# A change to a kernel

A Trainium2 kernel in raw Bass. Each change is traced through the code before it is run; then its result is given, and at the end why.

## The inputs

From the reference program:

~~~python
kernel_name = 'mk_decoder_preln_d1_seqx_r4_7cb0f6'
~~~

The reference program's inputs, by name, type and shape:

~~~text
x: float32 [2, 1024, 256]
ctx_768: float32 [2, 77, 192]
L0_attn_Wq: float32 [256, 256]
L0_attn_bq: float32 [256]
L0_attn_Wk: float32 [256, 256]
L0_attn_bk: float32 [256]
L0_attn_Wv: float32 [256, 256]
L0_attn_bv: float32 [256]
L0_attn_Wo: float32 [256, 256]
L0_attn_bo: float32 [256]
L0_attn_Wrf: float32 [1, 16, 16, 64]
L0_xattn_Wq: float32 [256, 256]
L0_xattn_bq: float32 [256]
L0_xattn_Wk: float32 [192, 256]
L0_xattn_bk: float32 [256]
L0_xattn_Wv: float32 [192, 256]
L0_xattn_bv: float32 [256]
L0_xattn_Wo: float32 [256, 256]
L0_xattn_bo: float32 [256]
L0_ffn_w_q: float32 [256, 512]
L0_ffn_w_k: float32 [256, 512]
L0_ffn_w_gate: float32 [256, 64]
L0_ffn_value_experts: float32 [8, 8, 256, 64]
L0_ffn_output_experts: float32 [8, 8, 64, 256]
~~~

## The kernel

This version passes the check below. Parts that the changes do not touch are left out, as marked.

~~~python
import concourse.bass as bass
from concourse import mybir
from contextlib import ExitStack
def decoder_layer(nc: bass.Bass, d, out: bass.AP):
    fp32 = mybir.dt.float32
    fp32r = mybir.dt.float32r
    bf16 = mybir.dt.bfloat16
    u32 = mybir.dt.uint32
    ALU = mybir.AluOpType
    ACT = mybir.ActivationFunctionType
    AX = mybir.AxisListType
    ACROSS_MAX = bass.bass_isa.ReduceOp.max
    P = 128
    B, S, D = d["x"].shape
    TT = S // P
    CH = 512
    NC = S // CH
    TC = CH // P
    DA = D // P
    HALF = P // 2
    H1, HD1, NF = 16, 16, 64
    V1W = HD1 + 1
    PAIRS1 = H1 // 2
    WIN = 3 * 2 * V1W
    EPS_LN = 1e-5
    H2, HD2 = 8, 32
    DCP, SKV = d["ctxT"].shape[0], d["ctxT"].shape[2] // B
    V2W = HD2 + 1
    K2 = H2 * SKV
    K2C = -(-K2 // P)
    K2L = K2 - (K2C - 1) * P
    FIRST2 = [c * P // SKV for c in range(K2C)]
    HEADS2 = [(min((c + 1) * P, K2) - 1) // SKV + 1 - FIRST2[c] for c in range(K2C)]
    WIDE2 = max(HEADS2) * V2W
    SCALE2 = float(HD2) ** -0.5
    H3, HD3, E3 = 8, 64, 8
    PAIRS3 = H3 // 2
    SCALE3 = float(HD3) ** -0.5
    HK = H3 * HD3
    G = H3 * E3
    BLOCKS = [(c, j) for c in range(NC) for j in range(TC * (c + 1))]
    NB = len(BLOCKS)
    NEP = E3 * PAIRS3
    RING = 4
    LAG = 2
    SLOTS = 2
    AHEAD = 3
    ctx = ExitStack()
    with ctx:
        def sb(name, shape, dt=fp32):
            return ctx.enter_context(nc.sbuf_tensor(name, shape, dt))
        X = sb("X", [P, B, TT, D])
        WkT, WqT, WvT, WoT = (sb(n, [P, DA, D]) for n in ("WkT", "WqT", "WvT", "WoT"))
        W0 = sb("W0", [P, DA, H1 // DA * NF])
        W2q, W2o = sb("W2q", [P, DA, D]), sb("W2o", [P, DA, D])
        Wg = sb("Wg", [P, DA, 96])
        expert = sb("expert", [P, 4 * D])
        expert_hi, expert_lo = (sb(n, [P, SLOTS, 4 * D], fp32r) for n in ("expert_hi", "expert_lo"))
        W3_hi, W3_lo = (sb(n, [P, 2, DA, HK], fp32r) for n in ("W3_hi", "W3_lo"))
        wide_hi, wide_lo = (sb(n, [P, DA, S], fp32r) for n in ("wide_hi", "wide_lo"))
        cols = sb("cols", [P, 8])
        rows = sb("rows", [P, 3, D])
        const = sb("const", [P, 2 * P + 96 + G + E3])
        ident = const[:, 0:P]
        eps_blk = const[:, P:2 * P]
        head_of = const[:, 2 * P:2 * P + 96]
        pick_f = const[:, 2 * P + 96:2 * P + 96 + G]
        iota_e = const[:, 2 * P + 96 + G:]
        ident_b = sb("ident_b", [P, P], bf16)
        neg = sb("neg", [P, 2, P], bf16)
        kblk = sb("kblk", [P, B, DA, 4 * SKV])
        vblk = sb("vblk", [P, B, K2C, WIDE2])
        xT = sb("xT", [P, DA, S])
        xn = sb("xn", [P, 2, D])
        st = sb("st", [P, 2, 6])
        mv = sb("mv", [P, 2, 2])
        ve = sb("ve", [P, 2, 1])
        minus_half = sb("minus_half", [P, 1])
        rstd = sb("rstd", [P, 2, 1])
        top = sb("top", [P, 2, H1])
        rc = sb("rc", [P, 2, H1])
        N1_at = lambda k: min(max(0, k - 1), PAIRS1 - 3) * 2 * V1W
        REGION = 15960
        region = sb("region", [P, REGION])
        at = [0]
        def view(words):
            v = region[:, at[0]:at[0] + words]
            at[0] += words
            assert at[0] <= REGION, at
            return v
        W2k = view(2 * D)[0:DCP].rearrange("p (i n) -> p i n", i=2)
        W2v = view(2 * D)[0:DCP].rearrange("p (i n) -> p i n", i=2)
        ctxT = view(2 * B * SKV)[0:DCP].rearrange("p (i n) -> p i n", i=2)
        v2 = expert[0:SKV, 0:B * H2 * V2W].rearrange("p (b h w) -> p b h w", b=B, h=H2)
        bv2 = view(D)
        neg_f = view(2 * P).rearrange("p (i s) -> p i s", i=2)
        at[0] = 0
        E1 = view(TT * H1 * NF).rearrange("p (t n) -> p t n", t=TT)
        kqT = view(DA * S).rearrange("p (a s) -> p a s", a=DA)
        phi_all = view(2 * H1 * NF)
        phi = phi_all.rearrange("p (i n) -> p i n", i=2)
        kk = phi_all.rearrange("p (a s) -> p a s", a=DA)
        V1_all = view((TT - 1) * H1 * V1W + (PAIRS1 - 1) * 2 * V1W + WIN)
        V1 = V1_all[:, 0:TT * H1 * V1W].rearrange("p (t h w) -> p t h w", t=TT, h=H1)
        mk_all = view(TT * H1)
        mk = mk_all.rearrange("p (t h) -> p t h", t=TT)
        ak_all = view(TT * H1)
        ak = ak_all.rearrange("p (t h) -> p t h", t=TT)
        ak_top = view(H1)
        k_max = view(H1)
        N1w = view(PAIRS1 * WIN).rearrange("p (k w) -> p k w", k=PAIRS1)
        at[0] = 5 * 1024
        cx = view(2 * D).rearrange("p (i n) -> p i n", i=2)
        cxT = view(2 * DA * P).rearrange("p (i a s) -> p i a s", i=2, a=DA)
        phT = view(2 * H1 * NF).rearrange("p (i n) -> p i n", i=2)
        at[0] = 0
        V3 = view(TT * PAIRS3 * 3 * HD3).rearrange("p (t a k) -> p t a k", t=TT, a=PAIRS3)
        V3_heads = V3.rearrange("p t a (i k) -> p t a i k", i=3)[:, :, :, 0:3:2, :]
        V3_ones = V3[:, :, :, HD3:2 * HD3]
        oT = view(PAIRS3 * S).rearrange("p (a s) -> p a s", a=PAIRS3)
        shared = at[0]
        PT = view(RING * CH).rearrange("p (n s) -> p n s", n=RING)
        after = at[0]
        at[0] = shared
        g3, gw, one = (view(TT * G).rearrange("p (t h e) -> p t h e", t=TT, h=H3) for _ in range(3))
        gidx = view(TT * H3).rearrange("p (t h) -> p t h", t=TT)
        at[0] = after
        raw = view(2 * S).rearrange("p (i s) -> p i s", i=2)
        MO = 4
        mo = raw.rearrange("p i (k s) -> p (i k) s", s=CH)
        mo_hi, mo_lo = (v.rearrange("p a (k s) -> p (a k) s", s=CH) for v in (wide_hi[:, :, :], wide_lo[:, :, :]))
        hot = view(TT * G).rearrange("p (t h e) -> p t h e", t=TT, h=H3)
        gtop = view(TT * H3).rearrange("p (t h) -> p t h", t=TT)
        mx = view(2 * NB).rearrange("p (i n) -> p i n", i=2)
        rden = view(S)
        kst, kx, qq, qx = ([sb(f"{n}{i}", [P, S], fp32r) for i in range(2)]
                           for n in ("kst", "kx", "qq", "qx"))
        picks = lambda e: (kst[0], kst[1], qq[0], qq[1])[e // 2][:, e % 2 * HK:(e % 2 + 1) * HK]
        gT = sb("gT", [P, S], fp32r)
        ps = ctx.enter_context(nc.psum_tensor("ps", [P, 8, CH], fp32))
        PER = dict(
            var_ready=3 * TT, rstd_ready=3 * TT, xn_ready=3 * TT, xnT_ps=3 * TT, xT_ready=3 * TT, bias_added=2 * TT,
            k_ps=2 * NC, k_sb=2 * NC, q_ps=2 * NC, q_sb=2 * NC, v_ps=TT, v_sb=TT, kk_sb=1, kk_ps=1,
            fk_ps=TT, fk_sub=TT, e_ready=TT, ak_top_ready=1, k_max_ready=1, ak_ready=1, w_ready=1, wv_ready=1,
            n_ps=2, n_blk=2 * PAIRS1, za_ps=1, n_ready=3,
            f_ps=2 * TT, f_sub=2 * TT, f_exp=2 * TT, fT_ps=2 * TT, fT_sb=2 * TT,
            num_ps=2 * TT, cx_ready=2 * TT, cxT_ps=2 * TT, cxT_sb=2 * TT, y_ps=2 * TT,
            q2_ps=2 * NC, q2_sb=2 * NC,
            gate_ps=NC, gate_exp=NC, g_ready=NC, gT_ps=1, gT_a=1, gT_v=1,
            val_ps=TT * E3, val_a=TT, val_v=TT * (E3 - 1), v3_ready=TT + 1, picks_ready=E3,
            qk_ps=PAIRS3 * 2 * NC, qk_sb=PAIRS3 * 2 * NC, qq_ready=2 * H3, kst_ready=2 * H3, qx_ready=H3, kx_ready=H3, o_sb=2 * H3 * NC,
            s_ps=H3 * NB, s_max=H3 * NB, tile_max=H3, mxT_ps=H3, m_row=H3,
            st_ps=H3 * NB, pt_ready=H3 * NB, av_used=H3 * NB, oT_ready=PAIRS3 * NC - 1 + TC,
            mask_ps=NC * NEP, mo_ready=NC * NEP, mo_hi_ready=NC * NEP, mo_lo_ready=NC * NEP,
            x_lo=TT, windows_clear=1, piece_hi=2 * E3, piece_lo=2 * E3, mo_used=NC * NEP, out_ready=TC,
        )
        sem = {n: ctx.enter_context(nc.semaphore(n)) for n in PER}
        single = ("const_in", "cols_in", "rows_in", "kv_in", "x_first", "x_second", "x_next", "w_a", "w_b", "w_c", "v2_placed", "stored",
                  "cleared", "w3_hi", "w3_lo", "blocks_clear", "casts", "c2k_ps", "c2v_ps", "c2k_sb", "c2v_sb", "dve_step")
        const_in, cols_in, rows_in, kv_in, x_first, x_second, x_next, w_a, w_b, w_c, v2_placed, stored, \
            cleared, w3_hi, w3_lo, blocks_clear, casts, c2k_ps, c2v_ps, c2k_sb, c2v_sb, dve_step = (
                ctx.enter_context(nc.semaphore(n)) for n in single)
        expert_in = ctx.enter_context(nc.semaphore("expert_in"))
        block = ctx.enter_context(nc.Block())
        def until(eng, name, b, k):
            if b * PER[name] + k > 0:
                eng.wait_ge(sem[name], b * PER[name] + k)
        SETUP = 7
        LOADS_KV, LOADS_A, LOADS_B = 5, 4, 4
        N1_RUNS = [(0, 1, 0), (1, PAIRS1 - 1, 2 * V1W), (PAIRS1 - 1, PAIRS1, 4 * V1W)]
        PIECES = 2 * E3
        V2_RUNS = [(h, max(h * SKV, c * P), min((h + 1) * SKV, (c + 1) * P), c)
                   for c in range(K2C) for h in range(FIRST2[c], FIRST2[c] + HEADS2[c])]
        NEXT_PIECE_AT = {(q - E3 - 1) * PAIRS3 * NC + 2: q for q in range(E3 + SLOTS, PIECES)}
        QUERIES_AT = {3: (0,), 4: (1,), 7: (2, 3)}
        OFFSET = (0, 10)
        VALUES_AT = OFFSET[1] + TT + 1
        LAST = VALUES_AT + TT
        GATES_AT, GATE_BANK = (VALUES_AT + 1, VALUES_AT + 4), (6, 5)
        SCORES = [(t, c) for t in range(TT) for c in range(t // TC + 1)]
        SCORES_AT = {3: (0, 1, 2), 4: (3, 4), 5: (5, 6), 6: (7, 8), 7: (9, 10), 8: (11,)}
        MAX_ROW_AT, MASKS_AT = 9, 9
        PROJECT_AT = (3, 5, 7, 10)
        SUM_BANK = (3, 7)
        MAX_BANKS = 3
        max_bank = lambda h, m: ((4, 5, 7) if h == 0 else (0, 1, 2))[m % MAX_BANKS]
        PROJECT_FIRST, SCORES_FIRST = 4 * TT, 5 * TT + 4
        ENDS = [sum(TC * (k + 1) for k in range(c + 1)) for c in range(NC)]
        def due(s, lag):
            return [(a, s - OFFSET[a] - lag) for a in range(2) if 0 <= s - OFFSET[a] - lag < TT]
        def piece_used(eng, b, q):
            if q < E3:
                until(eng, "val_ps", b, (q + 1) * TT)
            else:
                until(eng, "mo_used", b, (q - E3 + 1) * PAIRS3 * NC)
        @block.sync
        def _(sp):
            xv = d["x"].rearrange("b (t p) e -> b p t e", p=P)
            ov = out.rearrange("b (t p) e -> b p t e", p=P)
            sp.dma_start(X[:, 0, 0:TC, :], xv[0, :, 0:TC, :]).then_inc(x_first, 16)
            sp.dma_start(const[:, :], d["const"]).then_inc(const_in, 16)
            sp.dma_start(X[:, 0, TC:TT, :], xv[0, :, TC:TT, :]).then_inc(x_second, 16)
            sp.dma_start(rows[:, :, :], d["rows"]).then_inc(rows_in, 16)
            for w, n in ((W2k, "W2k"), (W2v, "W2v"), (ctxT, "ctxT"), (bv2, "bv2"), (neg_f, "neg_f")):
                sp.dma_start(w, d[n]).then_inc(kv_in, 16)
            sp.dma_start(cols[:, :], d["cols"]).then_inc(cols_in, 16)
            for w, n in ((WkT, "WkT"), (WqT, "WqT"), (WvT, "WvT"), (W0, "W0")):
                sp.dma_start(w[:, :, :], d[n]).then_inc(w_a, 16)
            for w, n in ((WoT, "WoT"), (W2q, "W2q"), (W2o, "W2o"), (Wg, "Wg")):
                sp.dma_start(w[:, :, :], d[n]).then_inc(w_b, 16)
            sp.dma_start(X[:, 1, :, :], xv[1]).then_inc(x_next, 16)
            sp.wait_ge(blocks_clear, 2)
            sp.wait_ge(c2v_sb, B)
            for bb in range(B):
                for h, r0, r1, c in V2_RUNS:
                    w0 = (h - FIRST2[c]) * V2W
                    sp.dma_start(vblk[r0 - c * P:r1 - c * P, bb, c, w0:w0 + V2W],
                                 v2[r0 - h * SKV:r1 - h * SKV, bb, h, :]).then_inc(v2_placed, 16)
            sp.wait_ge(v2_placed, 16 * B * len(V2_RUNS))
            sp.dma_start(expert[:, :], d["W3q"]).then_inc(w_c, 16)
            sp.wait_ge(w3_lo, 1)
            sp.dma_start(expert[:, :], d["W3k"]).then_inc(w_c, 16)
            sp.wait_ge(w3_lo, 2)
            for b in range(B):
                for q in range(PIECES):
                    g = b * PIECES + q
                    until(sp, "piece_lo", 0, g)
                    sp.dma_start(expert[:, :],
                                 d["value_experts" if q < E3 else "output_experts"][:, q % E3, :]
                                 ).then_inc(expert_in, 16)
                for i in range(TC):
                    until(sp, "out_ready", b, i + 1)
                    sp.dma_start(ov[b, :, 2 * i:2 * i + 2, :], X[:, b, 2 * i:2 * i + 2, :]).then_inc(stored, 16)
            sp.wait_ge(stored, B * TC * 16)
        @block.gpsimd
        def _(pool):
            cleared_so_far = [0]
            def clear(what, value):
                pool.memset(what, value).then_inc(cleared, 1)
                cleared_so_far[0] += 1
                pool.wait_ge(cleared, cleared_so_far[0])
            clear(minus_half[:, :], -0.5)
            def piece_low(b, q):
                g = b * PIECES + q
                until(pool, "piece_hi", b, q + 1)
                pool.tensor_tensor(expert_lo[:, g % SLOTS, :], expert[:, :],
                                   expert_hi[:, g % SLOTS, :].bitcast(fp32), ALU.subtract
                                   ).then_inc(sem["piece_lo"], 1)
                until(pool, "piece_lo", b, q + 1)
            def queries_low(b, h):
                i, own = h % 2, HALF * (h % 2)
                until(pool, "qq_ready", b, 2 * h + 1)
                if h >= 2:
                    until(pool, "st_ps", b, (h - 1) * NB)
                pool.tensor_tensor(qx[i][own:own + HALF, :], raw[own:own + HALF, 0, :],
                                   qq[i][own:own + HALF, :].bitcast(fp32), ALU.subtract
                                   ).then_inc(sem["qx_ready"], 1)
                until(pool, "qx_ready", b, h + 1)
            for b in range(B):
                def rstd_of(b, a, t):
                    until(pool, "var_ready", b, a * TT + t + 1)
                    pool.tensor_tensor(rstd[:, t % 2, :], ve[:, t % 2, :], minus_half[:, :],
                                       ALU.pow).then_inc(sem["rstd_ready"], 1)
                    until(pool, "rstd_ready", b, a * TT + t + 1)
                def add_bias(b, a, t):
                    until(pool, "xn_ready", b, a * TT + t + 1)
                    if b + a + t == 0:
                        pool.wait_ge(rows_in, 16)
                    pool.tensor_tensor(X[:, b, t, :], X[:, b, t, :], rows[:, 1 + a, :],
                                       ALU.add).then_inc(sem["bias_added"], 1)
                    until(pool, "bias_added", b, a * TT + t + 1)
                def norm_step(b, a, s):
                    if s < TT:
                        rstd_of(b, a, s)
                    if s and a < 2:
                        add_bias(b, a, s - 1)
                if b == 0:
                    for t in range(TT):
                        rstd_of(b, 0, t)
                    for t in range(TT):
                        add_bias(b, 0, t)
                    for i in range(2):
                        oth = HALF * (1 - i)
                        clear(qx[i][oth:oth + HALF, :].bitcast(fp32), 0.0)
                        clear(kx[i][oth:oth + HALF, :].bitcast(fp32), 0.0)
                        clear(kx[i][oth:oth + TT, :].bitcast(fp32), 1.0)
                until(pool, "oT_ready", b, 0)
                pool.memset(N1w, 0.0).then_inc(sem["windows_clear"], 1)
                until(pool, "windows_clear", b, 1)
                if b == 0:
                    for i in range(2):
                        pool.wait_ge(w3_hi, i + 1)
                        pool.tensor_tensor(W3_lo[:, i].rearrange("p a n -> p (a n)"), expert[:, :],
                                           W3_hi[:, i].rearrange("p a n -> p (a n)").bitcast(fp32), ALU.subtract
                                           ).then_inc(w3_lo, 1)
                        pool.wait_ge(w3_lo, i + 1)
                until(pool, "ak_top_ready", b, 1)
                pool.partition_all_reduce(k_max, ak_top, P, ACROSS_MAX).then_inc(sem["k_max_ready"], 1)
                for q in range(SLOTS):
                    piece_low(b, q)
                for a in (1, 2):
                    for s in range(TT + 1):
                        norm_step(b, a, s)
                pool.memset(V3_ones, 1.0).then_inc(sem["v3_ready"], 1)
                until(pool, "v3_ready", b, 1)
                for q in range(SLOTS, E3 + 1):
                    piece_low(b, q)
                    if q == PROJECT_FIRST // TT + 1:
                        queries_low(b, 0)
                for t in range(TT):
                    until(pool, "val_v", b, TT * (E3 - 2) + t + 1)
                    pool.tensor_tensor(V3_heads[:, t], V3_heads[:, t],
                                       gtop[:, t, :].rearrange("p (a i) -> p a i", i=2).unsqueeze(3)
                                       .broadcast_to([P, PAIRS3, 2, HD3]), ALU.mult).then_inc(sem["v3_ready"], 1)
                    until(pool, "v3_ready", b, t + 2)
                piece_low(b, E3 + 1)
                for h in range(1, H3):
                    queries_low(b, h)
                for e in range(E3):
                    until(pool, "st_ps", b, (H3 - 1 + e // 2 % 2) * NB)
                    until(pool, "picks_ready", b, e)
                    pool.tensor_copy(picks(e).rearrange("p (h k) -> p h k", h=H3),
                                     pick_f.rearrange("p (h e) -> p h e", h=H3)[:, :, e:e + 1]
                                     .broadcast_to([P, H3, HD3])).then_inc(sem["picks_ready"], 1)
                until(pool, "picks_ready", b, E3)
                for m in range(NC * NEP):
                    if m in NEXT_PIECE_AT:
                        piece_low(b, NEXT_PIECE_AT[m])
                    if b + 1 < B and m % 6 == 4 and m // 6 <= TT:
                        norm_step(b + 1, 0, m // 6)
        @block.scalar
        def _(act):
            def copy(dst, src, name):
                act.activation(dst, src, ACT.Copy).then_inc(sem[name], 1)
            def norm_evac(b, a, t):
                until(act, "xnT_ps", b, a * TT + t + 1)
                if a == 2:
                    act.activation(wide_hi[:, :, t * P:(t + 1) * P],
                                   ps[:, 7, 0:D].rearrange("p (a s) -> p a s", a=DA), ACT.Copy)
                copy(xT[:, :, t * P:(t + 1) * P],
                     ps[:, 7 if a else 3, 0:D].rearrange("p (a s) -> p a s", a=DA), "xT_ready")
            def biased(dst, n, bank, col, ready, name, b):
                c, half = n // 2, n % 2
                until(act, ready, b, n + 1)
                act.activation(dst[:, half, c * CH:(c + 1) * CH], ps[:, bank + n % 2, :], ACT.Identity,
                               bias=cols[:, col + half:col + half + 1]).then_inc(sem[name], 1)
            def piece_high(b, q):
                g = b * PIECES + q
                act.wait_ge(expert_in, 16 * (g + 1))
                if g >= SLOTS:
                    piece_used(act, (g - SLOTS) // PIECES, (g - SLOTS) % PIECES)
                copy(expert_hi[:, g % SLOTS, :], expert[:, :], "piece_hi")
            for t in range(TT):
                norm_evac(0, 0, t)
            act.wait_ge(cols_in, 16)
            act.wait_ge(blocks_clear, 2)
            act.wait_ge(c2k_ps, 1)
            for bb in range(B):
                for a in range(DA):
                    for h in range(4):
                        r = HD2 * h
                        last = act.activation(kblk[r:r + HD2, bb, a, h * SKV:(h + 1) * SKV],
                                              ps[r:r + HD2, a, bb * SKV:(bb + 1) * SKV], ACT.Identity,
                                              bias=cols[r:r + HD2, 6 + a:7 + a])
                last.then_inc(c2k_sb, 1)
            for b in range(B):
                for n in range(2 * NC):
                    biased(kqT, n, 2, 2, "k_ps", "k_sb", b)
                until(act, "k_sb", b, 2 * NC)
                act.activation(kk, kqT, ACT.Square).then_inc(sem["kk_sb"], 1)
                for t in range(TT):
                    for n in QUERIES_AT.get(t, ()):
                        biased(kqT, n, 7 - n % 2, 0, "q_ps", "q_sb", b)
                    until(act, "fk_sub", b, t + 1)
                    act.activation(E1[:, t, :], E1[:, t, :], ACT.Exp).then_inc(sem["e_ready"], 1)
                    if b == 0 and t in (1, 4):
                        i = t // 4
                        act.wait_ge(w_c, 16 * (i + 1))
                        act.activation(W3_hi[:, i].rearrange("p a n -> p (a n)"), expert[:, :], ACT.Copy
                                       ).then_inc(w3_hi, 1)
                def gates(c):
                    until(act, "gate_ps", b, c + 1)
                    act.activation(g3[:, c * TC:(c + 1) * TC].rearrange("p t h e -> p (t h e)"),
                                   ps[:, GATE_BANK[c], 0:TC * G], ACT.Exp, scale=-1.0).then_inc(sem["gate_exp"], 1)
                until(act, "ak_ready", b, 1)
                act.activation(ak_all, ak_all, ACT.Exp).then_inc(sem["w_ready"], 1)
                for s in range(LAST):
# ... lines 388 to 411 left out
                    for a, t in due(s, 6):
                        norm_evac(b, a + 1, t)
                        if a == 0 and t % TC == TC - 1:
                            for n in range(2 * (t // TC), 2 * (t // TC) + 2):
                                biased(kqT, n, 2, 4, "q2_ps", "q2_sb", b)
                    if s in GATES_AT:
                        gates(GATES_AT.index(s))
                    if 0 <= (t := s - VALUES_AT) < TT:
                        until(act, "val_ps", b, t + 1)
                        copy(V3_heads[:, t], ps[:, t % 4, :].rearrange("p (a i k) -> p a i k", i=2, k=HD3), "val_a")
                until(act, "gT_ps", b, 1)
                copy(gT[0:G, :].rearrange("p (i s) -> p i s", i=NC), ps[0:G, 4:4 + NC, :], "gT_a")
                def qk_evac(p, n):
                    i, c = n // NC, n % NC
                    until(act, "qk_ps", b, p * 2 * NC + n + 1)
                    if p and n == 0:
                        until(act, "kst_ready", b, 4 * p)
                        until(act, "qx_ready", b, 2 * p)
                        until(act, "kx_ready", b, 2 * p)
                        until(act, "qq_ready", b, 4 * p)
                    act.activation(raw[:, i, c * CH:(c + 1) * CH], ps[:, 6, :], ACT.Copy,
                                   scale=(SCALE3, 1.0)[i]).then_inc(sem["qk_sb"], 1)
                def split(h, k):
                    i, own, oth = h % 2, HALF * (h % 2), HALF * (1 - h % 2)
                    if k == 0:
                        until(act, "qk_sb", b, (h // 2 + 1) * 2 * NC)
                        if h >= 2:
                            until(act, "st_ps", b, (h - 1) * NB)
                        copy(qq[i][own:own + HALF, :], raw[own:own + HALF, 0, :], "qq_ready")
                    elif k == 1:
                        copy(qq[i][oth:oth + HALF, :], raw[own:own + HALF, 0, :], "qq_ready")
                    else:
                        copy(kx[i][own:own + HALF, :], raw[own:own + HALF, 1, :], "kx_ready")
                def masked_high(m):
                    until(act, "mo_ready", b, m + 1)
                    if m >= MO:
                        until(act, "mo_used", b, m - MO + 1)
                    copy(mo_hi[:, m % MO, :], mo[:, m % MO, :], "mo_hi_ready")
                def evacuate(h, c):
                    own, oth, cs = HALF * (h % 2), HALF * (1 - h % 2), slice(c * CH, (c + 1) * CH)
                    until(act, "av_used", b, h * NB + ENDS[c])
                    if h % 2 == 0 and h:
                        until(act, "oT_ready", b, (h // 2 - 1) * NC + c + 1)
                    copy(oT[own:own + HALF, h // 2, cs], ps[own:own + HALF, SUM_BANK[c], :], "o_sb")
                    copy(rden[own:own + HALF, cs], ps[oth:oth + HALF, SUM_BANK[c], :], "o_sb")
# ... lines 457 to 491 left out
        def _(dve):
            steps = [0]
            def step(ins):
                steps[0] += 1
                ins.then_inc(dve_step, 1)
                dve.wait_ge(dve_step, steps[0])
            def norm_stats(b, a, t):
                i = t % 2
                step(dve.bn_stats(st[:, i, :], X[:, b, t, :]))
                step(dve.bn_aggr(mv[:, i, :], st[:, i, :]))
                dve.tensor_scalar(ve[:, i, :], mv[:, i, 1:2], EPS_LN, None, ALU.add).then_inc(sem["var_ready"], 1)
            def norm_apply(b, a, t):
                i, idx = t % 2, a * TT + t
                x = X[:, b, t, :]
                until(dve, "rstd_ready", b, idx + 1)
                if idx >= 2:
                    until(dve, "xnT_ps", b, idx - 1)
                dve.tensor_scalar(xn[:, i, :], x, mv[:, i, 0:1], rstd[:, i, 0:1],
                                  ALU.subtract, ALU.mult).then_inc(sem["xn_ready"], 1)
# ... lines 511 to 531 left out
            for b in range(B):
# ... lines 533 to 573 left out
                for s in range(LAST):
                    if s - 2 in GATES_AT:
                        gates(GATES_AT.index(s - 2))
                    if s == 2:
                        until(dve, "za_ps", b, 1)
# ... lines 579 to 582 left out
                    for a, t in due(s, 0):
                        i = t % 2
                        H = (H1, H2)[a]
# ... lines 586 to 609 left out
                    for a, t in due(s, 2):
                        i = t % 2
                        H, HD, W = (H1, HD1, V1W) if a == 0 else (H2, HD2, V2W)
# ... lines 613 to 637 left out
                def split(h):
                    i, own, oth = h % 2, HALF * (h % 2), HALF * (1 - h % 2)
                    until(dve, "qk_sb", b, (h // 2 + 1) * 2 * NC)
                    if h >= 2:
                        until(dve, "st_ps", b, (h - 1) * NB)
                    dve.tensor_copy(kst[i][own:own + HALF, :], raw[own:own + HALF, 1, :]
                                    ).then_inc(sem["kst_ready"], 1)
                    until(dve, "kst_ready", b, 2 * h + 1)
                    dve.tensor_tensor(kst[i][oth:oth + HALF, :], raw[own:own + HALF, 1, :],
                                      kst[i][own:own + HALF, :].bitcast(fp32), ALU.subtract
                                      ).then_inc(sem["kst_ready"], 1)
                def maximum(h, m):
                    i, (t, c) = h % 2, SCORES[m]
                    if h >= 2 and m == 0:
                        until(dve, "mxT_ps", b, h - 1)
                    w, at_mx = min(CH, (t + 1) * P - c * CH), t + c * (TT - TC)
                    until(dve, "s_ps", b, h * NB + m + 1)
                    dve.tensor_reduce(mx[:, i, at_mx:at_mx + 1], ps[:, max_bank(h, m), 0:w], AX.X, ALU.max
                                      ).then_inc(sem["s_max"], 1)
                    if m == NB - 1:
                        until(dve, "s_max", b, (h + 1) * NB)
                        dve.tensor_tensor(mx[:, i, TC:TT], mx[:, i, TC:TT], mx[:, i, TT:NB], ALU.max
                                          ).then_inc(sem["tile_max"], 1)
                def max_row(h):
                    i, oth = h % 2, HALF * (1 - h % 2)
                    until(dve, "mxT_ps", b, h + 1)
                    if b == 0 and h < 2:
                        dve.wait_ge(cleared, SETUP)
                    dve.scalar_tensor_tensor(qx[i][oth:oth + TT, :].rearrange("p (t s) -> p t s", t=TT),
                                             ps[0:TT, 6, 0:P].unsqueeze(1).broadcast_to([TT, TT, P]), -1.0,
                                             ident[0:TT, 0:TT].unsqueeze(2).broadcast_to([TT, TT, P]),
                                             ALU.mult, ALU.mult).then_inc(sem["m_row"], 1)
                def normalise(p, c, k=0, parts=1):
                    cs = slice(c * CH + k * CH // parts, c * CH + (k + 1) * CH // parts)
                    until(dve, "o_sb", b, 2 * (NC * (2 * p + 1) + c + 1))
                    step(dve.reciprocal(rden[:, cs], rden[:, cs]))
                    dve.tensor_tensor(oT[:, p, cs], oT[:, p, cs], rden[:, cs], ALU.mult
                                      ).then_inc(sem["oT_ready"], 1)
# ... lines 676 to 698 left out
                def masked(m):
                    p, c = m // NC % PAIRS3, m % NC
                    until(dve, "mask_ps", b, m + 1)
                    if m >= MO:
                        until(dve, "mo_lo_ready", b, m - MO + 1)
                    dve.tensor_tensor(mo[:, m % MO, :], ps[:, m % AHEAD, :], oT[:, p, c * CH:(c + 1) * CH],
                                      ALU.mult).then_inc(sem["mo_ready"], 1)
# ... lines 706 to 736 left out
        def _(pe):
            mm = pe.matmul
            def norm_transpose(b, a, t):
                idx = a * TT + t
                until(pe, "xn_ready", b, idx + 1)
                until(pe, "xT_ready", b, idx)
                for h in range(DA):
                    last = pe.transpose(ps[:, 7 if a else 3, h * P:(h + 1) * P], xn[:, t % 2, h * P:(h + 1) * P], ident)
                last.then_inc(sem["xnT_ps"], 1)
# ... lines 746 to 763 left out
            def projection(n, bank, w, name):
                c, half = n // 2, n % 2
                for i in range(DA):
                    last = mm(ps[:, bank + n % 2, :], w[:, i, half * P:(half + 1) * P],
                              xT[:, i, c * CH:(c + 1) * CH], start=(i == 0), stop=(i == DA - 1))
                last.then_inc(sem[name], 1)
            def cross_keys_values():
                pe.wait_ge(kv_in, 16 * LOADS_KV)
                for a in range(DA):
                    for i in range(2):
                        last = mm(ps[:, a, 0:B * SKV], W2k[:, i, a * P:(a + 1) * P], ctxT[:, i, :],
                                  start=(i == 0), stop=(i == 1))
                last.then_inc(c2k_ps, 1)
                for bb in range(B):
                    for i in range(2):
                        last = mm(ps[0:SKV, 6 + bb, 0:D], ctxT[:, i, bb * SKV:(bb + 1) * SKV], W2v[:, i, :],
                                  start=(i == 0), stop=(i == 1))
                    last.then_inc(c2v_ps, 1)
# ... lines 782 to 786 left out
            for b in range(B):
# ... lines 788 to 823 left out
                def gates(c):
                    until(pe, "xT_ready", b, 2 * TT + (c + 1) * TC)
                    until(pe, "cx_ready", b, 2 * TT)
                    if c:
                        until(pe, "var_ready", b, 3 * TT)
                    for t in range(TC):
                        for i in range(DA):
                            last = mm(ps[:, GATE_BANK[c], t * G:t * G + 96],
                                      xT[:, i, (c * TC + t) * P:(c * TC + t + 1) * P], Wg[:, i, :],
                                      start=(t + i == 0), stop=(t == TC - 1 and i == DA - 1), skip_group_check=True)
                    last.then_inc(sem["gate_ps"], 1)
                for s in range(LAST):
# ... lines 836 to 902 left out
                    for a, t in due(s, 6):
                        norm_transpose(b, a + 1, t)
                        if a == 0 and t % TC == TC - 1:
                            until(pe, "xT_ready", b, TT + t + 1)
                            until(pe, "f_sub", b, TT + max(0, s - OFFSET[1] + 1))
                            for n in range(2 * (t // TC), 2 * (t // TC) + 2):
                                if n >= 2:
                                    until(pe, "q2_sb", b, n - 1)
                                projection(n, 2, W2q, "q2_ps")
                    if s in GATES_AT:
                        gates(GATES_AT.index(s))
                    if 0 <= (t := s - VALUES_AT) < TT:
                        until(pe, "xT_ready", b, 2 * TT + t + 1)
                        if t == 0:
# ... lines 917 to 919 left out
                def project(p, n):
                    which, c = n // NC, n % NC
                    until(pe, "qk_sb", b, p * 2 * NC + n)
                    if n in (0, 2 * NC - 1) and p:
                        until(pe, "m_row", b, 2 * p - 1 + (n > 0))
                    parts = [(w, x, i) for i in range(DA)
                             for w, x in ((W3_hi, wide_hi), (W3_lo, wide_hi), (W3_hi, wide_lo))]
                    for k, (w, x, i) in enumerate(parts):
                        last = mm(ps[:, 6, :], w[:, which, i, p * P:(p + 1) * P], x[:, i, c * CH:(c + 1) * CH],
                                  start=(k == 0), stop=(k == len(parts) - 1))
                    last.then_inc(sem["qk_ps"], 1)
# ... lines 931 to 946 left out
                def max_rows(h):
                    until(pe, "tile_max", b, h + 1)
                    until(pe, "qk_sb", b, min((h + 1) // 2 + 1, PAIRS3) * 2 * NC - (h % 2 and h + 1 < H3))
                    pe.transpose(ps[0:TT, 6, 0:P], mx[:, h % 2, 0:TT], ident).then_inc(sem["mxT_ps"], 1)
# ... lines 951 to 981 left out
                def mask(m):
                    n, c = m // NC, m % NC
                    e, p = n // PAIRS3, n % PAIRS3
                    until(pe, "mo_ready", b, m - AHEAD + 1)
                    until(pe, "picks_ready", b, e + 1)
                    mm(ps[:, m % AHEAD, :], picks(e)[:, p * P:(p + 1) * P], gT[:, c * CH:(c + 1) * CH],
                       start=True, stop=True).then_inc(sem["mask_ps"], 1)
# ... lines 989 to 1041 left out
def kernel(x, ctx_768, L0_attn_Wq, L0_attn_bq, L0_attn_Wk, L0_attn_bk, L0_attn_Wv, L0_attn_bv, L0_attn_Wo,
# ... lines 1043 to 1048 left out
    P = 128
    arr = lambda a: np.asarray(a)
    def halves(w):
        w = arr(w)
        return w.reshape(w.shape[0] // P, P, -1).transpose(1, 0, 2)
    x, c = arr(x), arr(ctx_768)
    B, S, D = x.shape
    DC = c.shape[2]
# ... lines 1057 to 1063 left out
    E, H, _, K = ve.shape
# ... lines 1065 to 1069 left out
    TT = S // P
    const = np.concatenate([
        np.eye(P), np.where(r // NF == k // NF, 1e-6, 0.0),
        (r // HD1 == np.arange(96)[None, :]), (r % (H * E) == np.arange(H * E)[None, :]),
        np.tile(np.arange(E)[None, :], (P, 1))], axis=1).astype(f)
# ... lines 1075 to 1094 left out
    for name, a in data.items():
        a = np.ascontiguousarray(a)
        arrays[f"in_{name}"] = a
        d[name] = nc.dram_tensor(f"in_{name}", a.shape, mybir.dt.from_np(a.dtype), kind="ExternalInput").ap()
    out = nc.dram_tensor("out_0", (B, S, D), mybir.dt.from_np(x.dtype), kind="ExternalOutput").ap()
# ... lines 1100 to 1103 left out
~~~

## The check

Each version is built for the chip and then run in the instruction-level simulator with its race detector on. The run must end, and the outputs must be finite and agree with the reference within bounds. A version can fail by a data race, a semaphore race, a deadlock, NaN or inf, wrong values, a read of memory that it has not written, or a refusal by the build. The simulator fills memory that was never written with NaN and refuses most reads of bytes that still belong to an earlier tile.

## Change 1, to the kernel above

~~~diff
--- before.py
+++ after.py
@@ -174,9 +174,9 @@
         NEXT_PIECE_AT = {(q - E3 - 1) * PAIRS3 * NC + 2: q for q in range(E3 + SLOTS, PIECES)}
         QUERIES_AT = {3: (0,), 4: (1,), 7: (2, 3)}
         OFFSET = (0, 10)
-        VALUES_AT = OFFSET[1] + TT + 1
+        VALUES_AT = OFFSET[1] + TT
         LAST = VALUES_AT + TT
-        GATES_AT, GATE_BANK = (VALUES_AT + 1, VALUES_AT + 4), (6, 5)
+        GATES_AT, GATE_BANK = (VALUES_AT + 2, VALUES_AT + 5), (6, 5)
         SCORES = [(t, c) for t in range(TT) for c in range(t // TC + 1)]
         SCORES_AT = {3: (0, 1, 2), 4: (3, 4), 5: (5, 6), 6: (7, 8), 7: (9, 10), 8: (11,)}
         MAX_ROW_AT, MASKS_AT = 9, 9
~~~

### Trace

1. The hunk in order.
 - `VALUES_AT` loses its `+ 1`. It places the first value product per token tile: PE into banks `t % 4`, semaphores `val_ps` and `val_a`, target `V3_heads`.
 - `LAST = VALUES_AT + TT` is unedited but follows, so every `for s in range(LAST)` shortens.
 - `GATES_AT` offsets change from 1 and 4 to 2 and 5; banks (6, 5) are unchanged.

2. Numbers. `SCORES_AT` lists indices 0 to 11. With `SCORES` that gives TT=8, TC=4, NC=2 and S=1024; DA=2 follows from the two-half projections. `VALUES_AT` was 10+8+1=19 and becomes 18. `LAST` goes from 27 to 26, so s ends at 25. `GATES_AT` was (20, 23) and is 18+2=20, 18+5=23: the gates do not move at all. Only the value products move, one step earlier.

3. Does the shorter loop drop work? DVE tests `s - 2 in GATES_AT`, so its gates run at s=22 and s=25; 25 is the last trip and is included. For a=1, `due(s, 6)` reaches t=7 at s=10+6+7=23. Values t=7 run at s=25 on PE and ACT. Every printed stage fits, and a stage of lag 8 would fit as well.

4. Inputs of the values. PE waits `until(pe, "xT_ready", b, 2 * TT + t + 1)`. For t=0 that is 17, from ACT's `norm_evac(b, 2, 0)` at s=16, now two steps ahead of s=18. For t=3 it is 20, s=19 against values at 21; for t=7 it is 24, s=23 against 25. `norm_evac` writes `wide_hi` before its counted copy to `xT`. The lines producing `wide_lo` and the operands of the value matmul are partly left out. The printed producers run ahead on every trip.

5. Can PE and ACT block each other? At s=18 ACT runs its s=18 stages, then waits `val_ps` at 1; PE runs its s=18 stages, then values t=0. At s=20 both do gates(0) before values t=2. At s=23 both do norm t=7, gates(1), values t=5. PE's gates(0) waits `cx_ready` 16, which DVE reaches in `due(s, 2)` for t=7 at s=19. Gates(1) waits `var_ready` 24. Both keep their old steps. DVE's visible gate stage at s=22 depends on ACT's gate at s=20. No cycle appears in these lines.

6. The critical question: does the wait under `if t == 0:` name something PE itself issues only at s=19? Its lines are left out. The last a=1 tile starts at s=17. The q2 projection's count `f_sub` at `TT + max(0, s - OFFSET[1] + 1)` equals 12 at s=13, so PE issues a=1 scores t=3 at s=13, which is lag 0. If the transposes follow at lag 1, tile 7 is transposed at s=18, before the values block of that same step. A wait on that evacuation would then be met by ACT or DVE in s=18. A wait on `cx_ready` 16 could hang if the numerator is issued at lag 2. The printed `cx_ready` wait stands in gates, whose step was held at 20. This point stays open.

7. Banks. Values use 0, 1, 2, 3, 0, 1, 2, 3 at s=18 to 25. Norm transposes use 7 and gates 6 and 5. Bank 0 is rewritten for t=4 at s=22, after ACT's t=0 copy at s=18; the explicit wait is left out, but its distance is still four steps. The q2 projections in banks 2 and 3 end at s=13. Early conflicts rest on the same unseen t=0 wait.

8. SBUF aliases. V3 takes 768 words per tile, 0 to 6143. `cx` is 5120 to 5631 and `cxT` 5632 to 6143. ACT's t=0 copy writes words below 768, formerly E1. Tile 6 (4608 to 5375, s=24) meets `cx`; tile 7 (5376 to 6143, s=25) meets `cx` and `cxT`. Gates(1) on PE at s=23 has waited `var_ready` 24, the statistics of the finished residual, hence after the last `cx` and `cxT` reads. The Trainium skill's tensor engine page says matmuls complete in program order, so ACT's `val_ps` wait for tiles 6 and 7 covers those reads. `g3` over `phi` keeps its timing. This suspicion closes.

9. Weighing. The shift is one step, the gates stand still and the final DVE gate exactly fits. The riskiest new access is values t=0 into bank 0 at s=18; the printed `xT_ready` line covers its `wide_hi` input, while its bank wait is unseen. If that wait named a step-19 event, the result would be a deadlock. No printed line shows such a failure, so the forecast is a pass with that reservation.

Verdict before the run: it passes the check (chance of passing: 66 in 100).

### Result

The version passed the check.

## Why change 1 passed

A near version deadlocked:

~~~text
DeadlockException: Deadlock detected!
simulate(): machine quiescent with 24 timeline(s) still parked — deadlock:
  core 0 I-108: parked on SemWait { wait: SyncWait { sync_type: semaphore, id: 172, ant_name: Some("piece_lo"), wait_mode: sem_ge_imm, wait_value: Some(3), wait_reg: None }, receive_overhead_ns: 0 }
  core 0 I-3081: parked on SemWait { wait: SyncWait { sync_type: semaphore, id: 139, ant_name: Some("gate_exp"), wait_mode: sem_ge_imm, wait_value: Some(2), wait_reg: None }, receive_overhead_ns: 7 }
[cut]
~~~

From that version to this one:

~~~diff
--- before.py
+++ after.py
@@ -177,5 +177,5 @@
         VALUES_AT = OFFSET[1] + TT
         LAST = VALUES_AT + TT
-        GATES_AT, GATE_BANK = (VALUES_AT + 1, VALUES_AT + 4), (6, 5)
+        GATES_AT, GATE_BANK = (VALUES_AT + 2, VALUES_AT + 5), (6, 5)
         SCORES = [(t, c) for t in range(TT) for c in range(t // TC + 1)]
         SCORES_AT = {3: (0, 1, 2), 4: (3, 4), 5: (5, 6), 6: (7, 8), 7: (9, 10), 8: (11,)}
~~~

The easiest break is the second gate product. `gates(c)` on PE waits `until(pe, "xT_ready", b, 2 * TT + (c + 1) * TC)`, which for c=1 is 16+8=24. Count 24 comes from ACT's `norm_evac` of tile 7 with a=2, after PE's own `norm_transpose(b, a + 1, t)` in `due(s, 6)`, at s=10+7+6=23. `VALUES_AT + 5` is 18+5=23, and in both the PE and ACT loops the `due(s, 6)` block stands before `if s in GATES_AT`, so the transpose is issued just ahead of the wait. For c=0 the count is 20, reached at s=19, and the gate runs at 20.

The near version's `VALUES_AT + 4` is 22. There `due(s, 6)` has given only tile 6, count 23, and PE waits for a transpose that it would issue one step later. ACT then waits for `gate_ps` 2 at s=22, and a wait for `gate_exp` 2 is parked, as the message shows; likely it is DVE's, at s=24. The parked `piece_lo` 3 is likely the SP's wait before the fourth expert piece, a follow-on. The deciding rule comes from the code: an in-order queue cannot wait for its own later instruction.

On a chip. No chip run of this version is shown, and a pass in the simulator leaves that open.

The trace in hindsight. The forecast was right. Step 2 decided it, with the gates held at 20 and 23, and step 5 lists "norm t=7, gates(1)" in the safe order. Step 5 names `var_ready` 24 for gates(1) but omits `xT_ready` 24, the wait that leaves no slack. Step 6 rested on left-out lines under `if t == 0:` and a guessed lag; the pass settles in the simulator that this wait does not hang. Step 7's doubt about bank reuse is likewise settled for the simulator only. Step 5's placing of `cx_ready` in `due(s, 2)` also rests on left-out lines.

To carry over. When a stage offset in a per-engine software pipeline is shortened, recompute for the last tile the step at which each awaited count is produced, and check that the waiting engine issues its own instructions on which that producer depends before the wait.
